# Cross-attention block with layer normalization and a top-two mixture-of-experts feed-forward

A Trainium2 kernel in raw Bass, and a series of changes to it. Each change is traced through the code, then its result is given.

The kernel takes 16 batches of 256 tokens through five stages, `n`, `a`, `b`, `c` and `r`: normalization, query and key projection, attention, output projection, and routing. In each full round of `batches` the five stages work on five successive batches, and the tensor, scalar and vector engines walk eight unit slots with extra stages placed in fixed slots. The vector engine also steps short chains (`statistics`, `route_top`, `combine_weights`, `take_slots`) between its other instructions through `between()`. Counting semaphores order the engines on SBUF buffers and on the eight PSUM banks, most of which serve several stages in turn. Routed rows are scattered to a per-expert region in DRAM, and after the batches each expert's tiles are loaded, multiplied and added into the output.

## The inputs

The reference program's inputs, by name, type and shape:

~~~text
x: float32 [16, 256, 256]
ctx_1024: float32 [16, 77, 256]
L0_xattn_w_q: float32 [256, 256]
L0_xattn_b_q: float32 [256]
L0_xattn_w_k: float32 [256, 256]
L0_xattn_b_k: float32 [256]
L0_xattn_w_v: float32 [256, 256]
L0_xattn_b_v: float32 [256]
L0_xattn_w_o: float32 [256, 256]
L0_xattn_b_o: float32 [256]
L0_ffn_router_w: float32 [256, 8]
L0_ffn_gate_w: float32 [8, 256, 1024]
L0_ffn_up_w: float32 [8, 256, 1024]
L0_ffn_down_w: float32 [8, 1024, 256]
~~~

## The kernel

This version passes the check below. Parts that the changes do not touch are left out, as marked.

~~~python
from contextlib import ExitStack
import numpy as np
import concourse.bass as bass
from concourse import mybir
from concourse.alu_op_type import AluOpType as ALU
F32 = mybir.dt.float32
F16 = mybir.dt.float16
I32 = mybir.dt.int32
U32 = mybir.dt.uint32
ACT = mybir.ActivationFunctionType
AX = mybir.AxisListType
P = 128
B, S, D = 16, 256, 256
KS = 77
H, DK = 16, 16
E, F = 8, 1024
T = B * S
KC = D // P
NT = S // P
FC = F // P
HG = 4
UNITS = NT * H // HG
VW = DK + 1
EPS = 1e-5
WS = 32.0
S_SCALE = 1.0 / (WS * WS * 4.0)
H_DOWN = 1.0 / 256.0
TS = 256
PAD = 2 * TS
REGION = T + PAD
RW = D + E + 1
WCOLS = 3 * KC * F
PIECE = 512
PIECES = WCOLS // PIECE
STEPS = FC // 2
RSQRT_SEED = 0x5F3759DF
LN_STEPS = 2 + 3 + 9 + 1
LOW_ON_ACT = (0, 2, 3, 4, 6, 7)
ROUTE = 3
SCATTER = 2 * NT * 16
LOW = -3.0e38
class At:
    def __init__(self, plus, reg=None, times=0):
        self.plus, self.reg, self.times = plus, reg, times
    def __add__(self, n):
        return At(self.plus + n, self.reg, self.times)
    def __sub__(self, n):
        return self + (-n)
    def value(self, per, k=0):
        n = per * self.plus + k
        return n if self.reg is None else self.reg * (per * self.times) + n
def after(eng, sem, value):
    if not isinstance(value, int) or value > 0:
        eng.wait_ge(sem, value)
def apart(eng, passed):
    eng.sem_inc(passed, 1)
def build(nc, x, ctx_t, w_q, b_q, w_k, b_k, w_v, b_v, w_o, b_o, router_w, gate_w, up_w, down_w, out):
    rows_dram = nc.dram_tensor("expert_rows", (E * REGION, RW), F32, kind="Internal").ap()
    x_tiles = x.rearrange("(b t p) d -> b p t d", t=NT, p=P)
    out_tiles = out[0:T, :].rearrange("(b t p) d -> b p t d", t=NT, p=P)
    with ExitStack() as stack:
        def sb(name, shape, dt=F32):
            return stack.enter_context(nc.sbuf_tensor(name, shape, dt))
        def bank(name):
            return stack.enter_context(nc.psum_tensor(name, [P, 512], F32))
        def sem(name):
            return stack.enter_context(nc.semaphore(name))
# ... lines 68 to 90 left out
        bo = sb("bo", [P, D])
        xin = sb("xin", [P, NT, D])
        xn = sb("xn", [P, NT, D])
        ln_stats = sb("ln_stats", [P, 2 * NT, 6])
        ln_mv = sb("ln_mv", [P, 2 * NT, 2])
# ... lines 96 to 109 left out
        k_diag = sb("k_diag", [P, 2, 2, KC, P // DK, KS], F16)
        v_parts = sb("v_parts", [KS, 2, 2, H, VW], F16)
        row_max = sb("row_max", [P, 2, HG])
        probs = sb("probs", [P, 2, HG, KS])
# ... lines 114 to 147 left out
        last_i = sb("last_i", [1, E], I32)
        e_stage = sb("e_stage", [P, WCOLS])
        e_hi = sb("e_hi", [P, 2, WCOLS], F16)
        e_lo = sb("e_lo", [P, 2, WCOLS], F16)
        raw = sb("raw", [P, 2, RW])
        tail_in = sb("tail_in", [P, 2, E + 1])
        xg = sb("xg", [P, KC, 2, TS], F16)
        g_act = sb("g_act", [P, 2, 512])
        h_full = sb("h_full", [P, 2, 512])
        h_hi = sb("h_hi", [P, FC, TS], F16)
        h_lo = sb("h_lo", [P, FC, TS], F16)
        w_row = sb("w_row", [P, 2])
        tok_row = sb("tok_row", [P, 2], U32)
        y_sb = sb("y_sb", [P, 2, D])
        banks = [bank(f"bank{n}") for n in range(8)]
        ps_score = [banks[0], banks[1]]
        ps_probs = [banks[2], banks[3]]
        ps_att, ps_a, ps_kv, ps_c = banks[4:8]
        ps_logits = ps_a[:, 0:NT * E].rearrange("p (t e) -> p t e", t=NT)
        ps_ranks = [ps_a[:, (NT + n) * E:(NT + n + 1) * E] for n in range(NT + 1)]
        ps_rank_pair = ps_a[:, NT * E:2 * NT * E].rearrange("p (t e) -> p t e", t=NT)
        ps_x2t = ps_kv[:].bitcast(F16).rearrange("p (c l s) -> p c l s", c=KC, l=2)
        ps_gate = [banks[0], banks[1]]
        ps_up = [banks[2], banks[3]]
        ps_y = [banks[4], banks[5]]
        ps_xt = [banks[6 + c][:, 0:TS].bitcast(F16).rearrange("p (l s) -> p l s", l=2) for c in range(KC)]
        passed = sem("passed")
        w_in = sem("w_in")
        r_in = sem("r_in")
        e_in = sem("e_in")
        w_hi_ready = sem("w_hi_ready")
        w_lo_ready = sem("w_lo_ready")
        bias_ready = sem("bias_ready")
        const_base = sem("const_base")
        const_ready = sem("const_ready")
        x_in = sem("x_in")
        xres_in = sem("xres_in")
        cx_in = sem("cx_in")
        xn_ready = sem("xn_ready")
        xt_turned = sem("xt_turned")
        xt_hi_ready = sem("xt_hi_ready")
        xt_lo_ready = sem("xt_lo_ready")
        q_made = sem("q_made")
        q_hi_ready = sem("q_hi_ready")
        q_lo_ready = sem("q_lo_ready")
        cx_hi_ready = sem("cx_hi_ready")
        cx_lo_ready = sem("cx_lo_ready")
# ... lines 195 to 230 left out
        cw_ready = sem("cw_ready")
        slots_ready = sem("slots_ready")
        row_hi_ready = sem("row_hi_ready")
        row_ready = sem("row_ready")
        scattered = sem("scattered")
        x2_out = sem("x2_out")
        counted = sem("counted")
# ... lines 238 to 263 left out
        def batches(eng, body):
            for first in range(4):
                body(*[At(first - stage) if first >= stage else None for stage in range(5)])
            with eng.Fori(0, (B - 4) // 2) as k:
                for odd in range(2):
                    body(*[At(4 + odd - stage, k, 2) for stage in range(5)])
            for first in range(B, B + 4):
                body(*[At(first - stage) if first - stage < B else None for stage in range(5)])
        def ahead(b, a, u):
            at, v = (b, u) if u < UNITS else (a, u - UNITS)
            return (at, v) if at else None
        def low_done(eng, i, u):
            back, v = divmod(u, UNITS)
            on_act = v in LOW_ON_ACT
            done = [w for w in range(v + 1) if (w in LOW_ON_ACT) == on_act]
            per = len(LOW_ON_ACT) if on_act else UNITS - len(LOW_ON_ACT)
            after(eng, lo_by_act if on_act else lo_by_dve, i.value(per, per * back + len(done)))
        def of_act(u):
            return len([w for w in LOW_ON_ACT if w <= u])
# ... lines 283 to 290 left out
        def _(sp):
            for n, w in enumerate((w_q, w_k, w_v, w_o)):
                sp.dma_start(w_stage[:, n, :, :], w.rearrange("(c p) e -> p c e", p=P)).then_inc(w_in, 16)
            sp.dma_start(xin[:], x_tiles[0]).then_inc(x_in, 16)
            sp.dma_start(cx[:], ctx_t[0].rearrange("(c p) k -> p c k", p=P)).then_inc(cx_in, 16)
            sp.dma_start(bq[:], b_q).then_inc(r_in, 16)
# ... lines 297 to 302 left out
            def load_a(j):
                after(sp, xn_ready, j.value(NT))
                sp.dma_start(xin[:], x_tiles[bass.ds(j.value(1), 1)].rearrange("a p t d -> p (a t) d")).then_inc(x_in, 16)
                after(sp, cx_lo_ready, j.value(1))
                sp.dma_start(cx[:], ctx_t[bass.ds(j.value(1), 1)].rearrange("a (c p) k -> p (a c) k", p=P)).then_inc(cx_in, 16)
            def store_c(j):
                after(sp, x2_ready, j.value(1, 1))
                sp.dma_start(out_tiles[bass.ds(j.value(1), 1)].rearrange("a p t d -> p (a t) d"), x2[:]).then_inc(x2_out, 16)
            def load_c(j):
                after(sp, x2_ready, j.value(1))
                sp.dma_start(xres[:], x_tiles[bass.ds(j.value(1), 1)].rearrange("a p t d -> p (a t) d")).then_inc(xres_in, 16)
            load_a(At(1))
            load_a(At(2))
            with sp.Fori(0, B - 3) as k:
                load_a(At(3, k, 1))
                store_c(At(0, k, 1))
                load_c(At(1, k, 1))
            for j in range(B - 3, B):
                store_c(At(j))
                if j + 1 < B:
                    load_c(At(j + 1))
            def pad_expert(e):
                at = sp.value_load(pad_i[0:1, bass.ds(e, 1)], min_val=0, max_val=E * REGION - PAD)
                for half in range(PAD // TS):
                    sp.dma_start(rows_dram[bass.ds(at + half * TS, TS), :].rearrange("(s p) w -> p s w", p=P),
                                 pads[:]).then_inc(pad_out, 16)
            sp.wait_ge(tables_ready, 5)
            sp.wait_ge(scattered, SCATTER * B + 16)
            sp.wait_ge(const_ready, 10)
            pad_expert(0)
            def tiles(e, parity, first, n):
                sp.wait_ge(pad_out, e * (16 * PAD // TS) + 16 * PAD // TS)
                apart(sp, passed)
                with sp.Fori(0, n) as j:
                    sp.wait_ge(raw_free, first + j + 1)
                    sp.dma_start(raw[:], rows_dram[bass.ds(e * REGION + j * TS, TS), :].rearrange(
                        "(s p) w -> p s w", p=P)).then_inc(raw_in, 16)
                pad_expert((e + 1) % E)
            experts(sp, tiles)
            total = sp.value_load(base_i[0:1, E - 1:E], min_val=0, max_val=2 * T // TS + E)
            last = sp.value_load(tiles_i[0:1, E - 1:E], min_val=2, max_val=T // TS)
            sp.wait_ge(pad_out, (E + 1) * 16 * PAD // TS)
            sp.wait_ge(raw_free, total + last + 1)
            sp.dma_start(raw[:], rows_dram[0:TS, :].rearrange("(s p) w -> p s w", p=P)).then_inc(raw_in, 16)
            sp.wait_ge(raw_in, (total + last) * 16 + 16)
            sp.wait_ge(x2_out, 16 * B)
            sp.wait_ge(added, (total + last) * 32 + 16)
            apart(sp, passed)
        @block.tensor
        def _(pe):
            def three(dst, a_hi, a_lo, b_hi, b_lo, chunks):
                for c in range(chunks):
                    pe.matmul(dst, a_hi(c), b_hi(c), start=c == 0, stop=False)
                    pe.matmul(dst, a_hi(c), b_lo(c), start=False, stop=False)
                    mm = pe.matmul(dst, a_lo(c), b_hi(c), start=False, stop=c == chunks - 1)
                return mm
            def turn_x(j):
                after(pe, xn_ready, j.value(NT, NT))
                after(pe, q_lo_ready, j.value(KC))
                after(pe, slots_ready, j.value(1, -2))
                for t in range(NT):
                    for c in range(KC):
                        mm = pe.transpose(ps_a[:, c * S + t * P:c * S + (t + 1) * P], xn[:, t, c * P:(c + 1) * P], ident[:])
                mm.then_inc(xt_turned, 1)
            def project_kv(j):
                after(pe, cx_lo_ready, j.value(1, 1))
                after(pe, kv_full, j.value(KC + 1))
                for m in range(KC):
                    three(ps_kv[:, m * KS:(m + 1) * KS],
                          lambda c: w_hi[:, 1, c, m * P:(m + 1) * P], lambda c: w_lo[:, 1, c, m * P:(m + 1) * P],
                          lambda c: cx_hi[:, c, :], lambda c: cx_lo[:, c, :], KC)
                three(ps_kv[0:KS, KC * KS:KC * KS + D], lambda c: cx_hi[:, c, :], lambda c: cx_lo[:, c, :],
                      lambda c: w_hi[:, 2, c, :], lambda c: w_lo[:, 2, c, :], KC).then_inc(kv_made, 1)
            def project_q(j):
                after(pe, xt_lo_ready, j.value(1, 1))
                for m in range(KC):
                    mm = three(ps_a[:, m * S:(m + 1) * S],
                               lambda c: w_hi[:, 0, c, m * P:(m + 1) * P], lambda c: w_lo[:, 0, c, m * P:(m + 1) * P],
                               lambda c: xt_hi[:, c, :], lambda c: xt_lo[:, c, :], KC)
                mm.then_inc(q_made, 1)
            def score(i, par, u):
                t, v = divmod(u, UNITS // NT)
                m, half = divmod(v, 2)
                if u == 0:
                    after(pe, q_lo_ready, i.value(KC, KC))
                    after(pe, kd_ready, i.value(1, 1))
                after(pe, shifted, i.value(UNITS, u - 1))
                keys = [k_diag[:, par, l, m, half * HG:(half + 1) * HG, :].rearrange("p h k -> p (h k)") for l in range(2)]
                three(ps_score[u % 2][:, 0:HG * KS],
                      lambda c: q_hi[:, par, m, t * P:(t + 1) * P], lambda c: q_lo[:, par, m, t * P:(t + 1) * P],
                      lambda c: keys[0], lambda c: keys[1], 1).then_inc(s_made, 1)
            def turn_probs(i, u):
                after(pe, exp_ready, i.value(UNITS, u + 1))
                low_done(pe, i, u - 2)
                for h in range(HG):
                    mm = pe.matmul(ps_probs[u % 2][0:KS, h * P:(h + 1) * P], probs[:, u % 2, h, :], ident[:], is_transpose=True,
                                   start=h == 0, stop=h == HG - 1)
                mm.then_inc(p_turned, 1)
            def take_high(i, u):
                after(pe, pt_hi_ready, i.value(UNITS, u + 1))
                pe.matmul(ps_probs[u % 2][0:KS, :], minus16[0:KS, 0:KS], pt_hi[:, u % 2, :],
                          start=False, stop=True, skip_group_check=True).then_inc(p_rest, 1)
            def weigh_values(i, par, u):
                t, v = divmod(u, UNITS // NT)
                if u == 0:
                    after(pe, kv_part, i.value(4, 4))
                if v == 0:
                    after(pe, att_ready, i.value(NT, t))
                low_done(pe, i, u)
                for g in range(HG):
                    h = v * HG + g
                    mm = three(ps_att[:, h * VW:(h + 1) * VW],
                               lambda c: pt_hi[:, u % 2, g * P:(g + 1) * P], lambda c: pt_lo[:, u % 2, g * P:(g + 1) * P],
                               lambda c: v_parts[:, par, 0, h, :], lambda c: v_parts[:, par, 1, h, :], 1)
                mm.then_inc(pv_made, 1)
            def turn_att(j):
# ... lines 419 to 423 left out
                mm.then_inc(at_turned, 1)
            def project_o(j):
                after(pe, at_lo_ready, j.value(1, 1))
                for t in range(NT):
                    mm = three(ps_c[:, t * D:(t + 1) * D],
                               lambda c: at_hi[:, c, t * P:(t + 1) * P], lambda c: at_lo[:, c, t * P:(t + 1) * P],
                               lambda c: w_hi[:, 3, c, :], lambda c: w_lo[:, 3, c, :], KC)
                mm.then_inc(o_made, 1)
            def turn_x2(r, par, a):
                after(pe, row_ready, r.value(2, 2))
                after(pe, kv_full, a.value(KC + 1, KC + 1) if a else (KC + 1) * B)
                parts = rows[:, par, :, 0:D].bitcast(F16)
                for c in range(KC):
                    for l in range(2):
                        for t in range(NT):
                            mm = pe.transpose(ps_x2t[:, c, l, t * P:(t + 1) * P],
                                              parts[:, t, l * D + c * P:l * D + (c + 1) * P], ident16[:])
                mm.then_inc(x2_turned, 1)
            def router(r, a):
                after(pe, x2t_ready, r.value(1, 1))
                after(pe, q_lo_ready, a.value(KC, KC) if a else KC * B)
                for t in range(NT):
                    mm = three(ps_logits[:, t, :],
                               lambda c: x2t[:, c, 0, t * P:(t + 1) * P], lambda c: x2t[:, c, 1, t * P:(t + 1) * P],
                               lambda c: r_hi[:, c, :], lambda c: r_lo[:, c, :], KC)
                mm.then_inc(logits_made, 1)
            def ranks(r):
                after(pe, both_ready, r.value(1, 1))
                pe.matmul(ps_ranks[0], before[:], both16[:, 0, :], start=True, stop=True)
                pe.matmul(ps_ranks[1], before[:], both16[:, 1, :], start=True, stop=False)
                pe.matmul(ps_ranks[1], ones16[:], both16[:, 0, :], start=False, stop=True)
                pe.matmul(ps_ranks[2], ones16[:], both16[:, 0, :], start=True, stop=False)
                pe.matmul(ps_ranks[2], ones16[:], both16[:, 1, :], start=False, stop=True).then_inc(ranks_made, 1)
            pe.wait_ge(const_ready, 10)
            pe.wait_ge(w_lo_ready, 5)
            def body(n, a, b, c, r):
                extra = {0: [(a, turn_x), (a, project_kv)],
                         1: [(c, turn_att), (a, project_q)],
                         2: [(r, lambda r: turn_x2(r, r.plus % 2, a))],
                         3: [(c, project_o), (r, lambda r: router(r, a))],
                         6: [(r, ranks)]}
                for u in range(UNITS):
                    if at := ahead(b, a, u + 2):
                        score(at[0], at[0].plus % 2, at[1])
                    if b:
                        turn_probs(b, u)
                    for at, stage in extra.get(u, []):
                        if at:
                            stage(at)
                    if b and u in LOW_ON_ACT:
                        take_high(b, u)
                    if b and u:
                        weigh_values(b, b.plus % 2, u - 1)
                if b:
                    weigh_values(b, b.plus % 2, UNITS - 1)
            batches(pe, body)
            def turn_rows(g):
                pe.wait_ge(raw_in, g * 16 + 16)
                parts = raw[:, :, 0:D].bitcast(F16)
                for c in range(KC):
                    for s in range(2):
                        for l in range(2):
                            mm = pe.transpose(ps_xt[c][:, l, s * P:(s + 1) * P],
                                              parts[:, s, l * D + c * P:l * D + (c + 1) * P], ident16[:])
                mm.then_inc(xg_turned, 1)
            def gate_up(g, parity, s):
                if s == 0:
                    pe.wait_ge(xg_act, g + 1)
                    pe.wait_ge(xg_vec, g + 1)
                if s >= 2:
                    pe.wait_ge(h_ready, g * STEPS + (s - 1))
                for k in range(2):
                    f = 2 * s + k
                    for m, dst in ((0, ps_gate[s % 2]), (1, ps_up[s % 2])):
                        at = lambda c: m * KC * F + c * F + f * P
                        mm = three(dst[:, k * TS:(k + 1) * TS],
                                   lambda c: e_hi[:, parity, at(c):at(c) + P], lambda c: e_lo[:, parity, at(c):at(c) + P],
                                   lambda c: xg[:, c, 0, :], lambda c: xg[:, c, 1, :], KC)
                mm.then_inc(gu_made, 1)
            def down(g, parity, s):
# ... lines 504 to 506 left out
                for k in range(2):
                    f = 2 * s + k
                    at = 2 * KC * F + f * D
                    for half in range(2):
                        lhs = [h[:, f, half * P:(half + 1) * P] for h in (h_hi, h_lo)]
                        rhs = [w[:, parity, at:at + D] for w in (e_hi, e_lo)]
                        pe.matmul(ps_y[half][:, 0:D], lhs[0], rhs[0], start=f == 0, stop=False)
                        pe.matmul(ps_y[half][:, 0:D], lhs[0], rhs[1], start=False, stop=False)
# ... lines 515 to 530 left out
            def tiles(e, parity, first, n):
                rest = pe.value_load(rest_i[0:1, bass.ds(e, 1)], min_val=1, max_val=T // TS - 1)
                last = pe.value_load(last_i[0:1, bass.ds(e, 1)], min_val=1, max_val=2 * T // TS + 2 * E)
                with pe.Fori(0, rest) as j:
                    tile(pe.snap(first + j), parity, parity)
                pe.wait_ge(e_lo_ready, e * PIECES + 2 * PIECES)
                tile(last, parity, 1 - parity)
            experts(pe, tiles)
        @block.scalar
        def _(act):
# ... lines 541 to 546 left out
            def split_x(j):
                after(act, xt_turned, j.value(1, 1))
                after(act, q_made, j.value(1))
                act.activation(xt_hi[:].rearrange("p c s -> p (c s)"), ps_a[:], ACT.Copy).then_inc(xt_hi_ready, 1)
            def split_q(j, par):
                after(act, q_made, j.value(1, 1))
                after(act, s_made, j.value(UNITS, -UNITS))
                for m in range(KC):
                    act.activation(q_hi[:, par, m, :], ps_a[:, m * S:(m + 1) * S], ACT.Identity,
                                   bias=bq32[:, m:m + 1]).then_inc(q_hi_ready, 1)
            def exponentials(i, u):
                after(act, shifted, i.value(UNITS, u + 1))
                act.activation(probs[:, u % 2, :, :], probs[:, u % 2, :, :], ACT.Exp, scale=S_SCALE).then_inc(exp_ready, 1)
            def split_probs(i, u):
                after(act, p_turned, i.value(UNITS, u + 1))
                after(act, pv_made, i.value(UNITS, u - 1))
                act.activation(pt_hi[:, u % 2, :], ps_probs[u % 2][0:KS, :], ACT.Copy).then_inc(pt_hi_ready, 1)
            def split_att(j):
                after(act, at_turned, j.value(1, 1))
                after(act, o_made, j.value(1))
                act.activation(at_hi[:].rearrange("p c s -> p (c s)"), ps_c[:], ACT.Copy).then_inc(at_hi_ready, 1)
            def copy_x2(r):
                after(act, x2_turned, r.value(1, 1))
                act.activation(x2t[:].rearrange("p c l s -> p (c l s)"), ps_x2t[:].rearrange("p c l s -> p (c l s)"),
                               ACT.Copy).then_inc(x2t_ready, 1)
            def router_exp(r):
                after(act, shift_ready, r.value(1, 1))
                act.activation(expl[:], expl[:], ACT.Exp, scale=1.0 / WS).then_inc(expl_ready, 1)
            def low_probs(i, u):
                after(act, p_rest, i.value(len(LOW_ON_ACT), of_act(u)))
                act.activation(pt_lo[:, u % 2, :], ps_probs[u % 2][0:KS, :], ACT.Copy).then_inc(lo_by_act, 1)
            def norm(j, which, src, dst, turned, per, ready, m):
                after(act, ln, m.value(LN_STEPS, LN_STEPS))
                after(act, turned, j.value(per))
                for t in range(NT):
                    at = which * NT + t
                    act.activation(dst[:, t, :], src[:, t, :], ACT.Identity, bias=ln_bias[:, at:at + 1],
                                   scale=ln_rstd[:, at:at + 1]).then_inc(ready, 1)
            def body(n, a, b, c, r):
                m = n or (c and c + 3)
                extra = {0: [(a, split_x)],
                         1: [(c, split_att), (a, lambda j: split_q(j, j.plus % 2))],
                         2: [(r, copy_x2)], 5: [(r, router_exp)],
                         7: [(n, lambda j: norm(j, 0, xin, xn, xt_turned, 1, xn_ready, m)),
                             (c, lambda j: norm(j, 1, x2, x2n, row_ready, 2, x2n_ready, m))]}
                for u in range(UNITS):
                    if b:
                        split_probs(b, u)
                    if at := ahead(b, a, u + 1):
                        exponentials(*at)
                    for at, stage in extra.get(u, []):
                        if at:
                            stage(at)
                    if b and u in LOW_ON_ACT:
                        low_probs(b, u)
            batches(act, body)
            def split_weights(e, parity, n):
                cols = slice(n * PIECE, (n + 1) * PIECE)
                act.activation(e_hi[:, parity, cols], e_stage[:, cols], ACT.Copy, scale=WS).then_inc(e_hi_ready, 1)
            act.wait_ge(e_in, 48)
            for n in range(PIECES):
                split_weights(0, 0, n)
            act.wait_ge(e_lo_ready, PIECES)
            load_expert(act, 1)
            act.wait_ge(xg_turned, 1)
            act.activation(xg[:, 0, :, :], ps_xt[0], ACT.Copy).then_inc(xg_act, 1)
            def silu_step(g, s):
# ... lines 614 to 621 left out
            def tile(g, e, parity, prepare):
                for n, s in enumerate((1, 2, 3, 0)):
                    silu_step(g if s else g + 1, s)
                    if prepare:
                        if n == 0:
# ... lines 627 to 630 left out
            def tiles(e, parity, first, n):
                tile(first, e, parity, True)
                act.wait_ge(e_lo_ready, e * PIECES + 2 * PIECES)
                load_expert(act, (e + 2) % E)
                with act.Fori(1, n) as j:
                    tile(act.snap(first + j), e, parity, False)
# ... lines 637 to 639 left out
        def _(dve):
            def twos(ap):
                return ap.unsqueeze(2)
# ... lines 643 to 657 left out
            def statistics(m, n, c):
                parts = [(0, t, xin) for t in range(NT)] * bool(n) + [(1, t, x2) for t in range(NT)] * bool(c)
                cols = slice(0 if n else NT, 2 * NT if c else NT)
                var, tmp, rstd, bias, mv = ln_var[:, cols], ln_tmp[:, cols], ln_rstd[:, cols], ln_bias[:, cols], ln_mv[:, cols, :]
                done = 0
                def step(ins):
                    nonlocal done
                    ins.then_inc(ln, 1)
                    done += 1
                def settle():
                    after(dve, ln, m.value(LN_STEPS, done))
                if n:
                    after(dve, x_in, n.value(16, 16))
                if c:
                    after(dve, x2_ready, c.value(1, 1))
                for which, t, src in parts:
                    ins = dve.bn_stats(ln_stats[:, which * NT + t, :], src[:, t, :])
                step(ins)
                yield
                settle()
                apart(dve, passed)
                for which, t, _ in parts:
                    ins = dve.bn_aggr(ln_mv[:, which * NT + t, :], ln_stats[:, which * NT + t, :])
                step(ins)
                yield
                settle()
                step(dve.tensor_scalar(var, mv[:, :, 1], EPS, None, ALU.add))
                yield
                settle()
                step(dve.tensor_scalar(tmp.bitcast(I32), var.bitcast(I32), 1, None, ALU.logical_shift_right))
                yield
                settle()
                if n:
                    after(dve, xn_ready, n.value(NT))
                if c:
                    after(dve, x2n_ready, c.value(NT))
                step(dve.tensor_scalar(rstd.bitcast(I32), tmp.bitcast(I32), -1.0, float(RSQRT_SEED), ALU.mult, ALU.add))
                for _ in range(3):
                    yield
                    settle()
                    step(dve.tensor_tensor(tmp, rstd, rstd, ALU.mult))
                    yield
                    settle()
                    step(dve.scalar_tensor_tensor(tmp, tmp, -0.5, var, ALU.mult, ALU.mult))
                    yield
                    settle()
                    step(dve.scalar_tensor_tensor(rstd, tmp, 1.5, rstd, ALU.add, ALU.mult))
                yield
                settle()
                step(dve.scalar_tensor_tensor(bias, mv[:, :, 0], -1.0, rstd, ALU.mult, ALU.mult))
                assert done == LN_STEPS
            def low_x(j):
                after(dve, xt_hi_ready, j.value(1, 1))
                dve.tensor_tensor(xt_lo[:].rearrange("p c s -> p (c s)"), ps_a[:], xt_hi[:].rearrange("p c s -> p (c s)"),
                                  ALU.subtract).then_inc(xt_lo_ready, 1)
# ... lines 713 to 719 left out
            def low_q(j, par):
                after(dve, q_hi_ready, j.value(KC, KC))
                for m in range(KC):
                    dve.scalar_tensor_tensor(q_lo[:, par, m, :], ps_a[:, m * S:(m + 1) * S], bq32[:, m:m + 1],
                                             q_hi[:, par, m, :], ALU.add, ALU.subtract).then_inc(q_lo_ready, 1)
            def shift(i, u, between):
                after(dve, s_made, i.value(UNITS, u + 1))
                scores = ps_score[u % 2][:, 0:HG * KS].rearrange("p (h k) -> p h k", h=HG)
                dve.tensor_reduce(row_max[:, u % 2, :], scores, AX.X, ALU.max).then_inc(max_ready, 1)
                between()
                after(dve, max_ready, i.value(UNITS, u + 1))
                after(dve, p_turned, i.value(UNITS, u - 1))
                dve.tensor_tensor(probs[:, u % 2, :, :], scores, twos(row_max[:, u % 2, :]).broadcast_to([P, HG, KS]),
                                  ALU.subtract).then_inc(shifted, 1)
                between()
            def low_probs(i, u):
                after(dve, pt_hi_ready, i.value(UNITS, u + 1))
                dve.tensor_tensor(pt_lo[:, u % 2, :], ps_probs[u % 2][0:KS, :], pt_hi[:, u % 2, :],
                                  ALU.subtract).then_inc(lo_by_dve, 1)
            def normalize(i, t):
                heads = ps_att[:, 0:H * VW].rearrange("p (h w) -> p h w", h=H)
                after(dve, pv_made, i.value(UNITS, (t + 1) * UNITS // NT))
                dve.reciprocal(inv_sum[:], heads[:, :, DK]).then_inc(inv_ready, 1)
                after(dve, inv_ready, i.value(NT, t + 1))
                after(dve, at_turned, i.value(1))
                dve.tensor_tensor(att[:, t, :].rearrange("p (h w) -> p h w", h=H), heads[:, :, 0:DK],
                                  twos(inv_sum[:]).broadcast_to([P, H, DK]), ALU.mult).then_inc(att_ready, 1)
# ... lines 747 to 757 left out
            def wide(ap):
                return ap.unsqueeze(2).broadcast_to([P, NT, E])
            def route_top(r):
                done = 0
                def step(ins):
                    nonlocal done
                    ins.then_inc(route, 1)
                    done += 1
                def settle():
                    after(dve, route, r.value(ROUTE, done))
                after(dve, logits_made, r.value(1, 1))
                apart(dve, passed)
                for t in range(NT):
                    ins = dve.max(top[:, t, :], ps_logits[:, t, :])
                step(ins)
                yield
                settle()
                dve.tensor_tensor(expl[:], ps_logits, wide(top[:, :, 0]), ALU.subtract).then_inc(shift_ready, 1)
                apart(dve, passed)
                for t in range(NT):
                    ins = dve.max_index(top_at[:, t, :], top[:, t, :], ps_logits[:, t, :])
                step(ins)
                yield
# ... lines 781 to 785 left out
                dve.tensor_tensor(both16[:], pick[:, :, 0, :], pick[:, :, 1, :], ALU.add).then_inc(both_ready, 1)
            def combine_weights(r, par):
                after(dve, expl_ready, r.value(1, 1))
                done = 0
                def step(ins):
                    nonlocal done
                    ins.then_inc(route_w, 1)
                    done += 1
                step(dve.tensor_reduce(prob_sum[:], expl[:], AX.X, ALU.add))
                yield
                after(dve, route_w, r.value(3, done))
                step(dve.reciprocal(prob_inv[:], prob_sum[:]))
                yield
                after(dve, route_w, r.value(3, done))
                after(dve, both_ready, r.value(1, 1))
                step(dve.tensor_tensor(weight[:], both16[:], wide(prob_inv[:]), ALU.mult))
                yield
                after(dve, route_w, r.value(3, done))
                after(dve, row_ready, r.value(2, 2))
                dve.tensor_tensor(rows[:, par, :, D:D + E], weight[:], expl[:], ALU.mult).then_inc(cw_ready, 1)
            def take_slots(r, par):
                after(dve, ranks_made, r.value(1, 1))
                done = 0
                def step(ins):
                    nonlocal done
                    ins.then_inc(route_s, 1)
                    done += 1
                def settle():
                    after(dve, route_s, r.value(4, done))
                step(dve.tensor_tensor(slot[:], ps_rank_pair, next_row[:].unsqueeze(1).broadcast_to([P, NT, E]), ALU.add))
                yield
                settle()
                step(dve.tensor_tensor(next_row[:], ps_ranks[NT], next_row[:], ALU.add))
                yield
                settle()
                step(dve.tensor_tensor(slot_of[:], pick[:], slot[:].unsqueeze(2).broadcast_to([P, NT, 2, E]), ALU.mult))
                yield
                settle()
                step(dve.tensor_reduce(slot_f[:], slot_of[:], AX.X, ALU.add))
                yield
                settle()
                dve.tensor_copy(slot_u[:, par, :, :], slot_f[:]).then_inc(slots_ready, 1)
            def body(n, a, b, c, r):
                m = n or (c and c + 3)
                under_way = []
                def between():
                    for chain in under_way:
                        next(chain, None)
                def finish(chain):
                    for _ in chain:
                        pass
                def start(chain):
                    under_way.append(chain)
                top_chain = route_top(r) if r else iter(())
                extra = {0: [(c, lambda j: normalize(j, 1)), (a, low_x)],
                         1: [(a, full_kv)],
                         2: [(a, lambda j: low_q(j, j.plus % 2)), (c, low_att)],
                         3: [(c, residual), (m, lambda j: start(statistics(j, n, c)))],
                         4: [(r, lambda j: start(top_chain)), (b, lambda j: normalize(j, 0))],
                         6: [(r, lambda j: finish(top_chain)), (r, lambda j: start(combine_weights(j, j.plus % 2)))],
                         7: [(r, lambda j: start(take_slots(j, j.plus % 2)))]}
                for u in range(UNITS):
                    if at := ahead(b, a, u + 1):
                        shift(*at, between)
                    for at, stage in extra.get(u, []):
                        if at:
                            stage(at)
                            between()
                    if b and u not in LOW_ON_ACT:
                        low_probs(b, u)
                        between()
                while under_way:
                    under_way = [chain for chain in under_way if next(chain, False) is None]
            batches(dve, body)
            dve.wait_ge(slots_ready, B + 1)
            done = 0
            def step(ins):
                nonlocal done
                ins.then_inc(counted, 1)
                done += 1
                dve.wait_ge(counted, done)
            step(dve.tensor_copy(count_f[:], region_i[0:1, :]))
            step(dve.tensor_tensor(count_f[:], next_row[0:1, :], count_f[:], ALU.subtract))
            step(dve.tensor_scalar(tiles_f[:], count_f[:], float(TS - 1), 1.0 / TS, ALU.add, ALU.mult))
            step(dve.tensor_scalar(tiles_f[:], tiles_f[:], (TS - 1) / (2.0 * TS), 2.0, ALU.subtract, ALU.max))
            dve.tensor_copy(tiles_i[:], tiles_f[:]).then_inc(tables_ready, 1)
            dve.tensor_copy(pad_i[:], next_row[0:1, :]).then_inc(tables_ready, 1)
            dve.wait_ge(tables_ready, 2)
            step(dve.tensor_copy(tiles_g[:], tiles_i[:]))
            step(dve.memset(base_a[:], 0.0))
            step(dve.tensor_copy(base_a[:, 1:E], tiles_g[:, 0:E - 1]))
            src, dst = base_a, base_b
            for by in (1, 2, 4):
# ... lines 879 to 907 left out
            def take_rows(g):
                dve.tensor_copy(tail_in[:], raw[:, :, D:RW]).then_inc(raw_free, 1)
# ... lines 910 to 913 left out
            def tile(g, e, parity, prepare):
                for n, s in enumerate((1, 2, 3, 0)):
                    if s == STEPS - 1:
# ... lines 917 to 920 left out
                        dve.wait_ge(meta_ready, g * 2 + 2)
                    h_step(g if s else g + 1, s)
                    if prepare:
                        for piece in range(3 * n, 3 * n + 3):
# ... lines 925 to 929 left out
            def tiles(e, parity, first, n):
                tile(first, e, parity, True)
                with dve.Fori(1, n) as j:
                    tile(dve.snap(first + j), e, parity, False)
            experts(dve, tiles)
        @block.gpsimd
        def _(pool):
# ... lines 937 to 961 left out
            for par in range(2):
                pool.memset(v_parts[:, par, 0, :, DK:VW], 1.0).then_inc(ones_set, 1)
                pool.memset(v_parts[:, par, 1, :, DK:VW], 0.0).then_inc(ones_set, 1)
            pool.wait_ge(const_ready, 10)
            pool.wait_ge(ones_set, 4)
            pool.dma_start(out[T:T + P, :], pads[:, 0, 0:D]).then_inc(added, 16)
            pool.dma_start(out[T + P:T + TS, :], pads[:, 1, 0:D]).then_inc(scattered, 16)
            def split_cx(j):
                after(pool, cx_in, j.value(16, 16))
# ... lines 971 to 993 left out
            def add_bias(j):
                after(pool, xres_in, j.value(16, 16))
                pool.tensor_tensor(xres[:], xres[:], bo[:].unsqueeze(1).broadcast_to([P, NT, D]), ALU.add).then_inc(xb_ready, 1)
# ... lines 997 to 1008 left out
            def scatter(r, par):
# ... lines 1010 to 1013 left out
                for t in range(NT):
                    for k in range(2):
                        pool.indirect_dma_start(rows_dram, bass.IndirectOffsetOnAxis(slot_u[:, par, t, k:k + 1], 0),
                                                rows[:, par, t, :], None).then_inc(scattered, 16)
            def body(n, a, b, c, r):
                if a:
# ... lines 1020 to 1032 left out
            def tiles(e, parity, first, n):
                with pool.Fori(0, n) as j:
                    g = pool.snap(first + j)
                    pool.wait_ge(added, g * 32 + 16)
                    pool.wait_ge(meta_ready, g * 2 + 2)
                    for half in range(2):
                        pool.wait_ge(y_ready, g * 2 + (half + 2))
                        apart(pool, passed)
                        pool.indirect_dma_start(out, bass.IndirectOffsetOnAxis(tok_row[:, half:half + 1], 0),
                                                y_sb[:, half, :], None, compute_op=ALU.add).then_inc(added, 16)
            experts(pool, tiles)
def kernel(**inputs):
# ... lines 1045 to 1061 left out
    args = [nc.dram_tensor(n, a.shape, mybir.dt.from_np(a.dtype), kind="ExternalInput").ap() for n, a in arrays.items()]
    args.append(nc.dram_tensor("out_0", (T + TS, D), F32, kind="ExternalOutput").ap())
# ... lines 1064 to 1067 left out
~~~

## The check

Each version is built for the chip and then run in the instruction-level simulator with its race detector on. The run must end, and the outputs must be finite and agree with the reference within bounds. A version can fail by a data race (a PSUM bank conflict among them), a semaphore race, a deadlock, NaN or inf, wrong values, a read of memory that it has not written, or a refusal by the build. The simulator fills memory that was never written with NaN and refuses most reads of bytes that still belong to an earlier tile.

## Change 1, to the kernel above

~~~diff
--- before.py
+++ after.py
@@ -467,13 +467,13 @@
                         score(at[0], at[0].plus % 2, at[1])
                     if b:
                         turn_probs(b, u)
+                    if b and u:
+                        weigh_values(b, b.plus % 2, u - 1)
                     for at, stage in extra.get(u, []):
                         if at:
                             stage(at)
                     if b and u in LOW_ON_ACT:
                         take_high(b, u)
-                    if b and u:
-                        weigh_values(b, b.plus % 2, u - 1)
                 if b:
                     weigh_values(b, b.plus % 2, UNITS - 1)
             batches(pe, body)
@@ -587,12 +587,12 @@
                 extra = {0: [(a, split_x)],
                          1: [(c, split_att), (a, lambda j: split_q(j, j.plus % 2))],
                          2: [(r, copy_x2)], 5: [(r, router_exp)],
-                         7: [(n, lambda j: norm(j, 0, xin, xn, xt_turned, 1, xn_ready, m)),
+                         8: [(n, lambda j: norm(j, 0, xin, xn, xt_turned, 1, xn_ready, m)),
                              (c, lambda j: norm(j, 1, x2, x2n, row_ready, 2, x2n_ready, m))]}
-                for u in range(UNITS):
-                    if b:
+                for u in range(UNITS + 1):
+                    if b and u < UNITS:
                         split_probs(b, u)
-                    if at := ahead(b, a, u + 1):
+                    if u < UNITS and (at := ahead(b, a, u + 1)):
                         exponentials(*at)
                     for at, stage in extra.get(u, []):
                         if at:
@@ -842,8 +842,8 @@
                          2: [(a, lambda j: low_q(j, j.plus % 2)), (c, low_att)],
                          3: [(c, residual), (m, lambda j: start(statistics(j, n, c)))],
                          4: [(r, lambda j: start(top_chain)), (b, lambda j: normalize(j, 0))],
-                         6: [(r, lambda j: finish(top_chain)), (r, lambda j: start(combine_weights(j, j.plus % 2)))],
-                         7: [(r, lambda j: start(take_slots(j, j.plus % 2)))]}
+                         6: [(r, lambda j: finish(top_chain)), (r, lambda j: start(combine_weights(j, j.plus % 2))),
+                             (r, lambda j: start(take_slots(j, j.plus % 2)))]}
                 for u in range(UNITS):
                     if at := ahead(b, a, u + 1):
                         shift(*at, between)
~~~

The change runs `weigh_values` before the extra stages and `take_high` on the tensor engine, moves `norm` to a ninth slot behind the last `low_probs`, and starts `take_slots` one slot earlier. Two things are to be checked: whether `ranks` can raise `ranks_made` without needing vector work queued behind `take_slots`, and whether nothing ahead of `norm` in the scalar queue waits on `xn_ready` or `x2n_ready` from that `norm`.

In vector slot 6 `shift` handles unit 7 of `b`, `both_ready` is issued by the end of `finish(top_chain)` at the latest, and the first step of `take_slots` then waits for `ranks_made`. Behind it stands the shift of unit 0 of `a`. Tensor slot 6 puts three things before `ranks`: `score` of that unit 0, which needs seven of `b`'s eight `shifted` counts, `q_lo_ready` from vector slot 2, and `kd_ready`; `turn_probs` of unit 6, which needs an exponential of scalar slot 5; and `weigh_values` of unit 5, which needs the `lo_by_dve` count of vector slot 5. That vector work is already issued, and the kernel above awaits that `score` too, `kd_ready` included, behind no more vector work than this, so `ranks_made` arrives.

In the scalar queue `split_x` depends on `turn_x`, which asks `xn_ready` for 2(a + 1) counts; with a = n - 1 these come from earlier rounds. `statistics` asks for 2n of `xn_ready` and 2c of `x2n_ready`, earlier rounds again. `copy_x2` depends on `turn_x2` and its 2r + 2 = 2c counts of `row_ready`, which the `norm` of `c` itself awaits. The last `low_probs` needs `take_high` of unit 7, behind `weigh_values` of unit 6, whose low part was written in scalar slot 6. Nothing ahead of `norm` needs that `norm`.

Verdict: it passes the check.

Result: the version passed the check.

## Change 2, to the kernel above

~~~diff
--- before.py
+++ after.py
@@ -857,7 +857,7 @@
                 while under_way:
                     under_way = [chain for chain in under_way if next(chain, False) is None]
             batches(dve, body)
-            dve.wait_ge(slots_ready, B + 1)
+            dve.wait_ge(slots_ready, B)
             done = 0
             def step(ins):
                 nonlocal done
~~~

The change lowers by one the count of `slots_ready` for which the vector engine waits after its batches, before it computes the tables. Two things are to be checked: whether the last update of `next_row` in `take_slots` is complete before the `count_f` and `pad_i` steps read it, and whether every later reader of the last `slot_u` has a wait of its own for that copy.

`take_slots` raises `slots_ready` once per batch, 16 times, by its closing copy into `slot_u`. In round 4 `turn_x` of batch 3 asks for 1 before `ranks` of batch 0 is issued, so the passing kernel has one increment from elsewhere, and a wait for 16 can pass with the last copy still running. `next_row`, however, is written by the second of four steps. The third is issued only after `settle()` has seen `route_s` at 4·15 + 2 = 62, and the copy after 64. `while under_way` issues the whole chain before `dve.wait_ge(slots_ready, B)`, so `next_row` is final when `count_f` and `pad_i` read it.

`slot_u` is read by `indirect_dma_start` in `scatter`, on the gpsimd queue. The lowered wait stands in the vector queue behind all rounds. `scatter` runs the same code for batch 0, long before the vector engine gets there, as for batch 15, so this wait never ordered it. `SP` also still waits for `SCATTER * B + 16` before any padding is written. Both keep their order.

Verdict: it passes the check.

Result: the version passed the check.

## Change 3, to the kernel above

~~~diff
--- before.py
+++ after.py
@@ -439,9 +439,8 @@
                             mm = pe.transpose(ps_x2t[:, c, l, t * P:(t + 1) * P],
                                               parts[:, t, l * D + c * P:l * D + (c + 1) * P], ident16[:])
                 mm.then_inc(x2_turned, 1)
-            def router(r, a):
+            def router(r):
                 after(pe, x2t_ready, r.value(1, 1))
-                after(pe, q_lo_ready, a.value(KC, KC) if a else KC * B)
                 for t in range(NT):
                     mm = three(ps_logits[:, t, :],
                                lambda c: x2t[:, c, 0, t * P:(t + 1) * P], lambda c: x2t[:, c, 1, t * P:(t + 1) * P],
@@ -460,7 +459,7 @@
                 extra = {0: [(a, turn_x), (a, project_kv)],
                          1: [(c, turn_att), (a, project_q)],
                          2: [(r, lambda r: turn_x2(r, r.plus % 2, a))],
-                         3: [(c, project_o), (r, lambda r: router(r, a))],
+                         3: [(c, project_o), (r, router)],
                          6: [(r, ranks)]}
                 for u in range(UNITS):
                     if at := ahead(b, a, u + 2):
~~~

The change removes the wait on `q_lo_ready` from `router` and drops its argument `a`. Two things are to be checked: whether the wait on `at_lo_ready` in `project_o`, with the vector engine's order, places the reads of `ps_a` in `low_q` before the writes of `ps_logits`, and whether that ordering also holds in the first and last rounds, where some stages are absent.

`low_q` reads `ps_a` in vector slot 2; `low_att` follows it in the same list and `residual` in slot 3. `project_o` waits for `at_lo_ready`. The scalar `split_att` raises only `at_hi_ready`, and gpsimd cannot read `ps_c`, so that count comes from the vector stages of `c` that stand behind `low_q`. The Trainium skill (PSUM page) makes the vector queue strict FIFO, so the count follows the reads of `low_q`. In tensor slot 3 the list names `project_o` before `router`, so the writes of `ps_logits` come after that wait. The scalar reads of `ps_a` in `split_q` (slot 1) precede `copy_x2` (slot 2), whose `x2t_ready` the router still awaits.

`a` exists in rounds 1 to 16, `c` in rounds 3 to 18 and `r` in rounds 4 to 19. In rounds 0 to 3 no router is called. Wherever `a` and `r` meet, rounds 4 to 16, `c` is present and `project_o` waits. From round 17 on there is no `low_q`; the last one, for batch 15, is over before `project_o` of round 16 passes its wait, and the later routers follow that on the tensor queue. Every write is ordered.

Verdict: it passes the check.

Result: the version passed the check.

## Change 4, to the kernel above

~~~diff
--- before.py
+++ after.py
@@ -327,7 +327,7 @@
                     sp.dma_start(rows_dram[bass.ds(at + half * TS, TS), :].rearrange("(s p) w -> p s w", p=P),
                                  pads[:]).then_inc(pad_out, 16)
             sp.wait_ge(tables_ready, 5)
-            sp.wait_ge(scattered, SCATTER * B + 16)
+            sp.wait_ge(scattered, SCATTER * (B + 1))
             sp.wait_ge(const_ready, 10)
             pad_expert(0)
             def tiles(e, parity, first, n):
@@ -359,7 +359,6 @@
             def turn_x(j):
                 after(pe, xn_ready, j.value(NT, NT))
                 after(pe, q_lo_ready, j.value(KC))
-                after(pe, slots_ready, j.value(1, -2))
                 for t in range(NT):
                     for c in range(KC):
                         mm = pe.transpose(ps_a[:, c * S + t * P:c * S + (t + 1) * P], xn[:, t, c * P:(c + 1) * P], ident[:])
~~~

The change raises the count of `scattered` awaited before the first `pad_expert` to `SCATTER * (B + 1)` and removes the wait on `slots_ready` from `turn_x`. Two things are to be checked: whether all increments of `scattered` issued before that wait add up to the new count, and whether the reads of `ps_ranks` in `take_slots` finish before `turn_x` overwrites `ps_a`.

`SCATTER` is 2·2·16 = 64. The printed increments of `scattered` are 16 from the store to `out[T + P:T + TS, :]` and four times 16 per batch, 1024 over 16 batches: 1040. The wait now asks for 64·17 = 1088, which is 48 more, so `sp` would stop there. That wait stands behind `tables_ready`, raised only after all batches; the second place is met earlier, in the rounds.

In vector slot 7 the fifteenth and last `statistics` step goes out, then the close of `combine_weights`, then the first `take_slots` step, which reads `ps_rank_pair`. The drain loop next issues the `next_row` step, which reads `ps_ranks[NT]`. In the next round `turn_x` writes `ps_a`, the same bank, and waits for `xn_ready` and `q_lo_ready`. `xn_ready` comes from `norm`, whose only wait on a vector count is for `ln`, up to that fifteenth step; `q_lo_ready` asks for the `low_q` of the round before, in slot 2. Neither covers the two later reads, which `slots_ready` used to cover. The transposes write the bank unordered against the vector read: a data race.

Verdict: it fails with a data race.

Result: the version failed with a data race.

~~~text
PsumBankConflict: PSUM bank conflict (core 0): PE WRITE(bank5) and the earlier DVE READ(bank5) both use PSUM bank 5, partitions 0-31, and nothing orders them: the earlier instruction is DVE instruction #211 and engine PE is only synchronized with DVE instructions through #208. Two engines may not access one 2048-byte PSUM bank within the same 32-partition quadrant at the same time, reads included and whether or not their bytes overlap (here partitions 0-127 on DVE and 0-127 on PE): the bank is one single-ported RAM per partition and the hardware does not arbitrate. On trn2 the NEFF runs to completion and NRT reports TRAINIUM_NC_ERROR_TYPE_PSUM_COLLISION (NRT_EXEC_COMPLETED_WITH_ERR, code 1004), a colliding read can return corrupted data and a colliding Activation or DVE write is mostly dropped; measured for every pairing of a PE write, an Activation read or write and a DVE read or write in one block, clean across quadrants and across banks. Order the two with a semaphore wait, or put them on different banks. (neuron-cc's scheduler fences such pairs, in a pass concourse does not run; Tile serializes the accesses to each PSUM bank.)
[cut]
~~~

## Change 5, to the kernel above

~~~diff
--- before.py
+++ after.py
@@ -163,9 +163,9 @@
         ps_score = [banks[0], banks[1]]
         ps_probs = [banks[2], banks[3]]
         ps_att, ps_a, ps_kv, ps_c = banks[4:8]
-        ps_logits = ps_a[:, 0:NT * E].rearrange("p (t e) -> p t e", t=NT)
-        ps_ranks = [ps_a[:, (NT + n) * E:(NT + n + 1) * E] for n in range(NT + 1)]
-        ps_rank_pair = ps_a[:, NT * E:2 * NT * E].rearrange("p (t e) -> p t e", t=NT)
+        ps_logits = ps_att[:, H * VW:H * VW + NT * E].rearrange("p (t e) -> p t e", t=NT)
+        ps_ranks = [ps_att[:, H * VW + (NT + n) * E:H * VW + (NT + n + 1) * E] for n in range(NT + 1)]
+        ps_rank_pair = ps_att[:, H * VW + NT * E:H * VW + 2 * NT * E].rearrange("p (t e) -> p t e", t=NT)
         ps_x2t = ps_kv[:].bitcast(F16).rearrange("p (c l s) -> p c l s", c=KC, l=2)
         ps_gate = [banks[0], banks[1]]
         ps_up = [banks[2], banks[3]]
~~~

The change moves `ps_logits`, `ps_ranks` and `ps_rank_pair` from the bank of `ps_a` to the columns of `ps_att` behind the attention values. Two things are to be checked: whether vector reads and tensor writes of the `ps_att` bank are kept apart in time among `route_top`, `take_slots`, `normalize` and `weigh_values`, and whether no accumulation group in that bank is open when another issues `start=True`.

`ps_att` fills columns 0 to 271 of its bank; the router results now take columns 272 to 311 of the same bank. In tensor slot 3 `router` raises `logits_made`, then `take_high` of unit 3 and `weigh_values` of unit 2 follow, and slot 4 holds `weigh_values` of unit 3. In vector slot 4 `route_top` is started ahead of `normalize(j, 0)`. Its `dve.max(top[:, t, :], ps_logits[:, t, :])` waits for `logits_made` alone, and the shift of unit 5 before it reaches only tensor work ahead of `router`. So the matmuls of units 2 and 3 write the bank unordered against this read. The Trainium skill (PSUM page) forbids two engines on one bank and quadrant at once, even at disjoint columns. With `ps_a`, attention wrote a different bank.

On the tensor queue each group is issued whole: three matmuls per head in `weigh_values`, six per tile in `router`, and one or two per region in `ranks`. None is open when another issues `start=True`, which clears bits and no data, so the second place holds. The first is a data race in `route_top`.

Verdict: it fails with a data race.

Result: the version failed with a data race.

~~~text
PsumBankConflict: PSUM bank conflict (core 0): DVE READ(bank4) and the earlier PE WRITE(bank4) both use PSUM bank 4, partitions 0-31, and nothing orders them: the earlier instruction is PE instruction #597 and engine DVE is only synchronized with PE instructions through #564. Two engines may not access one 2048-byte PSUM bank within the same 32-partition quadrant at the same time, reads included and whether or not their bytes overlap (here partitions 0-127 on PE and 0-127 on DVE): the bank is one single-ported RAM per partition and the hardware does not arbitrate. On trn2 the NEFF runs to completion and NRT reports TRAINIUM_NC_ERROR_TYPE_PSUM_COLLISION (NRT_EXEC_COMPLETED_WITH_ERR, code 1004), a colliding read can return corrupted data and a colliding Activation or DVE write is mostly dropped; measured for every pairing of a PE write, an Activation read or write and a DVE read or write in one block, clean across quadrants and across banks. Order the two with a semaphore wait, or put them on different banks. (neuron-cc's scheduler fences such pairs, in a pass concourse does not run; Tile serializes the accesses to each PSUM bank.)
[cut]
~~~

## Change 6, on top of change 1

~~~diff
--- before.py
+++ after.py
@@ -842,8 +842,8 @@
                          2: [(a, lambda j: low_q(j, j.plus % 2)), (c, low_att)],
                          3: [(c, residual), (m, lambda j: start(statistics(j, n, c)))],
                          4: [(r, lambda j: start(top_chain)), (b, lambda j: normalize(j, 0))],
-                         6: [(r, lambda j: finish(top_chain)), (r, lambda j: start(combine_weights(j, j.plus % 2))),
-                             (r, lambda j: start(take_slots(j, j.plus % 2)))]}
+                         6: [(r, lambda j: finish(top_chain)), (r, lambda j: start(combine_weights(j, j.plus % 2)))],
+                         7: [(r, lambda j: start(take_slots(j, j.plus % 2)))]}
                 for u in range(UNITS):
                     if at := ahead(b, a, u + 1):
                         shift(*at, between)
~~~

The change starts `take_slots` in slot 7 of the vector engine's body instead of slot 6, behind the shift for the next batch. Two things are to be checked: whether `take_slots` can raise `slots_ready` without needing tensor work queued behind the wait in `turn_x`, and whether `statistics`, draining beside it in the `under_way` loop, still completes the `ln` count that `norm` awaits.

The slot 7 shift needs `score` of unit 0 of `a` and `turn_probs` of unit 6 of `b`, both in tensor slot 6. `take_slots` needs `ranks_made` from that same slot, then only `route_s`, raised by its own steps. `combine_weights` needs `expl_ready` from scalar slot 5 and `row_ready`, already awaited by `turn_x2`. All this tensor work precedes `turn_x` of the next round. That `turn_x` of batch j asks for j - 2: earlier rounds give j - 3 from `take_slots`, and one increment comes from outside, since in the version it starts from `turn_x` of batch 3 needs 1 before any `ranks`. The count is met.

`statistics` starts in slot 3 and moves at each `between()`: in a full round 1, 4, 3, 4 and 3 times over slots 3 to 7, which makes 15 = `LN_STEPS`. In shorter rounds the `under_way` loop issues the rest, with `statistics` listed ahead of `take_slots`. Its waits on `xn_ready` (2n) and `x2n_ready` (2c) are met by earlier rounds. `norm` therefore receives its 15m + 15 counts of `ln`.

Verdict: it passes the check.

Result: the version passed the check.
